# A change to a kernel

A Trainium2 kernel in raw Bass. Each change is traced through the code before it is run; then its result is given, and at the end why.

## The inputs

From the reference program:

~~~python
kernel_name = 'mk_conv_attn_hybrid_d4_conv_nchw512_r2_e3ce12'
~~~

The reference program's inputs, by name, type and shape:

~~~text
x: float32 [4, 256, 32, 32]
L0_conv_g_w: float32 [1, 256]
L0_conv_g_b: float32 [1]
L0_conv_theta_w: float32 [1, 256]
L0_conv_theta_b: float32 [1]
L0_conv_phi_w: float32 [1, 256]
L0_conv_phi_b: float32 [1]
L0_conv_w_w: float32 [256, 1]
L0_conv_w_b: float32 [256]
L0_conv_bn_gamma: float32 [256]
L0_conv_bn_beta: float32 [256]
L0_conv_bn_mean: float32 [256]
L0_conv_bn_var: float32 [256]
L0_conv_fc1_w: float32 [32, 256]
L0_conv_fc2_w: float32 [256, 32]
L1_conv_Wq: float32 [256, 256]
L1_conv_Wkv: float32 [512, 256]
L1_conv_Wo: float32 [256, 256]
L1_conv_bo: float32 [256]
L2_attn_ip_w: float32 [256, 256]
L2_attn_ip_b: float32 [256]
L2_attn_fw_ln_g: float32 [2, 256]
L2_attn_fw_ln_b: float32 [2, 256]
L2_attn_fw_slow_w: float32 [2, 776, 256]
L2_attn_fw_out_w: float32 [2, 256, 256]
L2_attn_ff_ln_g: float32 [256]
L2_attn_ff_ln_b: float32 [256]
L2_attn_ff_w1: float32 [1024, 256]
L2_attn_ff_b1: float32 [1024]
L2_attn_ff_w2: float32 [256, 1024]
L2_attn_ff_b2: float32 [256]
L2_ffn_input_patterns: float32 [1024, 256]
L2_ffn_process_input_weights: float32 [512, 1024]
L2_ffn_process_values: float32 [512, 128]
L2_ffn_output_input_weights: float32 [1024, 128]
L2_ffn_output_patterns: float32 [1024, 256]
L3_attn_w_qkv: float32 [256, 768]
L3_attn_conv_w: float32 [8, 8]
L3_attn_conv_b: float32 [8]
L3_attn_bn_gamma: float32 [8]
L3_attn_bn_beta: float32 [8]
L3_attn_w_out: float32 [256, 256]
L3_attn_b_out: float32 [256]
L3_ffn_w1: float32 [8, 256, 512]
L3_ffn_b1: float32 [8, 512]
L3_ffn_w2: float32 [8, 512, 256]
L3_ffn_b2: float32 [8, 256]
L3_ffn_wg: float32 [256, 8]
L3_ffn_bg: float32 [8]
~~~

## The kernel

This version passes the check below. Parts that the changes do not touch are left out, as marked.

~~~python
from contextlib import ExitStack
import concourse.bass as bass
from concourse import mybir
ALU = mybir.AluOpType
ACT = mybir.ActivationFunctionType
AX = mybir.AxisListType
F32 = mybir.dt.float32
P = 128
B, C, HW = 4, 256, 1024
T = B * HW
CH = C // P
GROUP = 512
NG = T // GROUP
TILE = 128
NT = T // TILE
HEADS, DH = 8, 32
# ... lines 17 to 24 left out
        self.eng, self.sem, self.n = eng, sem, 0
# ... lines 26 to 42 left out
class Core:
    def __init__(self, nc, ctx, d):
        self.nc, self.ctx, self.d, self.sems = nc, ctx, d, []
        self.X = self.sb("X", [P, CH, T])
# ... lines 47 to 52 stand in the diff
    def sb(self, name, shape, ctx=None):
        return (ctx or self.ctx).enter_context(self.nc.sbuf_tensor(name, shape, F32))
    def sem(self, name):
        self.sems.append(self.nc.alloc_semaphore(name=name))
        return self.sems[-1]
# ... lines 58 to 64 left out
    def const(self, name, lo=0, hi=P):
        return self.K[lo:hi, CONST[name], :]
    def load_table(self, act, func):
        act.activation(self.warm[:, self.warmed:self.warmed + 1], self.K[:, 0, 0:1], func)
# ... lines 69 to 87 stand in the diff
    W = 14
    R = 32
    with ExitStack() as ctx:
        sb = lambda n, s: k.sb(n, s, ctx)
        rep = sb("c_rep", [P, 3, CH, P])
        rep_b = sb("c_rep_b", [P, 3])
        fc1 = sb("c_fc1", [P, CH, R])
        fc2 = sb("c_fc2", [R, C])
        wv = sb("c_wv", [P, CH, C])
        wo = sb("c_wo", [P, CH, C])
# ... lines 98 to 119 left out
        s_w, s_map, s_th, s_pool, s_fc1, s_hid, s_fc2, s_exp, s_gst, s_gavg, s_gvar, s_gsd, s_pg, s_joint = (
# ... lines 121 to 140 stand in the diff
                        for q in range(3):
# ... lines 142 to 159 left out
                def average(b):
                    pe.wait_ge(s_gst, b + 1)
                    at = 16 + 2 * CH * b
                    pe.matmul(bank[6][:, at:at + 2 * CH], k.const("gn_avg"), gs[:, b, :],
# ... lines 164 to 169 stand in the diff
                    squeeze(b - 1)
                    average(b - 2)
                squeeze(B - 1)
# ... lines 173 to 178 stand in the diff
                    for o in range(CH):
                        for n in range(2):
                            for h in range(CH):
                                mm = pe.matmul(bank[base + 2 * o + n][:, 0:2 * W * W],
                                               w[:, h, P * o:P * o + P],
                                               src[:, h, 2 * n:2 * n + 2, :].rearrange("p b w -> p (b w)"),
                                               start=(h == 0), stop=(h == CH - 1))
# ... lines 186 to 192 stand in the diff
                    act.wait_ge(s_map, b + 1)
# ... lines 194 to 225 left out
            @block.vector
# ... lines 227 to 232 stand in the diff
                own.done(dve.tensor_tensor(inv[:, 1, :], inv[:, 0, :], vec("bn_gamma"), ALU.mult))
                own.done(dve.tensor_tensor(inv[:, 2, :], inv[:, 1, :], vec("w_w"), ALU.mult))
                own.done(dve.tensor_scalar(inv[:, 2, :], inv[:, 2, :], 1.0 / HW, None, ALU.mult))
# ... lines 236 to 242 stand in the diff
                        own.done(dve.scalar_tensor_tensor(J[:, :], bank[3 * n + 1][:, :], rep_b[:, 1:2],
# ... lines 244 to 320 left out
                            last = dve.tensor_tensor(v, v, o, ALU.add)
# ... lines 322 to 328 stand in the diff
        sq = k.sb(f"{name}_sq", [P, SET, CH, GROUP], ctx)
# ... lines 330 to 343 stand in the diff
            @block.tensor
            def _(pe):
                def mean(g):
# ... lines 347 to 400 left out
            def _(dve):
# ... lines 402 to 425 left out
                for g in range(SET, NG):
# ... lines 427 to 445 stand in the diff
        quarter = lambda j: slice(32 * j, 32 * j + 32)
        part = lambda j: slice(HALF * (j % 2), HALF * (j % 2) + HALF)
        pair = lambda j: slice(64 * (j // 2), 64 * (j // 2) + 64)
# ... lines 449 to 464 stand in the diff
                    for h in range(CH):
                        mm = pe.matmul(bank[o], w[:, h, P * o:P * o + P], to[:, h, GROUP * g:GROUP * g + GROUP],
                                       start=(h == 0), stop=(h == CH - 1))
                    mm.then_inc(s_mm, 1)
# ... lines 469 to 492 left out
                def spread_roots(s):
                    pe.wait_ge(s_rstd, s + 1)
                    if s:
                        pe.wait_ge(s_out, 2 * s)
                    for j in (0, 2, 1, 3):
                        mm = pe.matmul(bank[6 + j // 2][:, part(j)],
# ... lines 499 to 518 stand in the diff
            def _(act):
                k.load_table(act, ACT.Sqrt)
                act.wait_ge(s_eps, 1)
# ... lines 522 to 542 left out
                if shift is not None:
                    act.wait_ge(s_shift, NG * CH)
            @block.vector
            def _(dve):
                def take(g, o):
# ... lines 548 to 554 stand in the diff
                    if add:
                        dve.scalar_tensor_tensor(ap, bank[o], k.vec(bias, o) if bias else 0.0, ap,
                                                 ALU.add, ALU.add).then_inc(s_ev, 1)
# ... lines 558 to 575 left out
                for t in range(NS + 2):
# ... lines 577 to 587 left out
                    if t >= 2:
# ... lines 589 to 614 stand in the diff
                            if f >= 4:
                                pe.wait_ge(s_relu, i * 2 * FT + u * FT + f - 3)
                            for h in range(CH):
                                mm = pe.matmul(bank[f % 4][:, :], w1[:, h, P * f:P * f + P],
                                               H[:, h, bass.ds(i * 2 * GROUP + u * GROUP, GROUP)],
                                               start=(h == 0), stop=(h == CH - 1))
                            mm.then_inc(s_up, 1)
                        pe.wait_ge(s_relu, i * 2 * FT + (u + 1) * FT)
                        pe.wait_ge(s_out, i * 4 + 2 * u + 2)
                        for o in range(CH):
                            for f in range(FT):
                                mm = pe.matmul(bank[4 + 2 * u + o][:, :], w2[:, f, P * o:P * o + P],
                                               hid[:, u, f, :], start=(f == 0), stop=(f == FT - 1))
# ... lines 628 to 634 stand in the diff
                            act.wait_ge(s_up, i * 2 * FT + u * FT + f + 1)
                            act.activation(hid[:, u, f, :], bank[f % 4][:, :], ACT.Relu,
                                           bias=b1[:, f:f + 1]).then_inc(s_relu, 1)
            @block.vector
            def _(dve):
                k.credit(dve, s_out, 4)
                with dve.Fori(0, NG // 2) as i:
                    for u in range(2):
                        for o in range(CH):
                            dve.wait_ge(s_down, i * 4 + 2 * u + o + 1)
                            to = Y[:, o, bass.ds(i * 2 * GROUP + u * GROUP, GROUP)]
                            dve.scalar_tensor_tensor(to, bank[4 + 2 * u + o][:, :], k.vec("ff_b2", o), to,
                                                     ALU.add, ALU.add).then_inc(s_out, 1)
                            dve.wait_ge(s_out, i * 4 + 2 * u + o + 5)
                            sum_to = k.X[:, o, bass.ds(i * 2 * GROUP + u * GROUP, GROUP)]
                            dve.tensor_tensor(sum_to, sum_to, to, ALU.add).then_inc(s_x, 1)
# ... lines 651 to 664 stand in the diff
# ... lines 665 to 667 left out
        tr = sb("tr", [P, 3, 2, TILE])
        compact = lambda n: sb(n, [P, HEADS, DH])
        l8, l8t, bg, loff, z1, z2, tt, z3, l2 = (compact(n) for n in "l8 l8t bg loff z1 z2 tt z3 l2".split())
        qm = sb("qm", [P, HEADS, DH])
# ... lines 672 to 675 left out
        r0, rk = sb("r0", [P, HEADS, 2, DH]), sb("rk", [P, HEADS, 2, DH])
# ... lines 677 to 685 stand in the diff
# ... lines 686 to 688 left out
        place = lambda g, j: 4 * (j % 2) + 2 * g + j // 2
# ... lines 690 to 703 left out
# ... lines 704 to 710 stand in the diff
                    if inv:
                        sp.wait_ge(s_qm, v + 1)
                        sp.dma_start(there(v, 2), qm[:, :, :].rearrange("p h j -> p (h j)")).then_inc(s_om, 16)
# ... lines 714 to 752 left out
            def _(pe):
# ... lines 754 to 823 left out
                def body(i, new, inv, sol, rec):
# ... lines 825 to 917 left out
                    if new:
# ... lines 919 to 925 stand in the diff
                def spread(to, of, scale, sig, at=rows):
# ... lines 927 to 985 left out
            def _(dve):
# ... lines 987 to 1091 left out
                        solved(s)
# ... lines 1093 to 1114 stand in the diff
    NJ = LANES * (EACH + max(SET_OUT))
    lane = lambda j: j % LANES
    turn_of = lambda j: j // LANES - SET_OUT[lane(j)]
    real = lambda j: 0 <= j < NJ and 0 <= turn_of(j) < EACH
    layer = lambda j: turn_of(j) % 3
# ... lines 1120 to 1130 stand in the diff
        total = sb("total", [P, LANES, 2])
# ... lines 1132 to 1139 left out
        at = sb("at", [P, 2]); mine = sb("mine", [P, 2, 8]); best = sb("best", [P, 2, 8]); kth = sb("kth", [P, 2, 2])
# ... lines 1141 to 1149 stand in the diff
# ... lines 1150 to 1169 left out
        middle = lambda l: 2 * LAYERS[l][1] - 1 - LAYERS[l][0]
# ... lines 1171 to 1183 stand in the diff
                def begin(j):
                    pool.wait_ge(s_g, n_act(j - 1, 1))
# ... lines 1186 to 1220 left out
            def _(pe):
# ... lines 1222 to 1273 left out
                def to_result(s):
# ... lines 1275 to 1280 left out
                    pe.wait_ge(s_tc, n_turn(s, 1))
                    for h in range(CH):
                        for c in range(N_OUT // P):
                            mm = pe.matmul(bank[2][:, 2 * TILE * h:2 * TILE * h + 2 * TILE], w_out[:, c, P * h:P * h + P],
# ... lines 1285 to 1294 stand in the diff
                            scores(s, 1)
# ... lines 1296 to 1461 left out
        def _(pe):
            for u in range(2):
                mm = pe.matmul(k.bank[0][0:1, 0:1], unsure[:, u:u + 1], k.const("one")[:, 0:1], start=(u == 0),
                               stop=(u == 1))
            mm.then_inc(s_sum, 1)
        @block.vector
        def _(dve):
            dve.wait_ge(s_sum, 1)
            dve.tensor_copy(flag[:, :], k.bank[0][0:1, 0:1]).then_inc(s_flag, 1)
            dve.wait_ge(s_flag, 1)
@stage
def search_stage(k, H):
    nc, d = k.nc, k.d
    TAKEN = -(2.0 ** 100)
    N_IN, N_PROC, N_OUT, D_PV = 1024, 512, 1024, 128
    K_IN, K_PROC, K_OUT = 128, 64, 128
    with ExitStack() as ctx:
        sb = lambda n, s: k.sb(f"ps_{n}", s, ctx)
        w_in = sb("w_in", [P, CH, N_IN])
        w_proc = sb("w_proc", [P, N_IN // P, N_PROC])
        w_val = sb("w_val", [P, N_PROC // P, D_PV])
        w_oi = sb("w_oi", [P, N_OUT])
        w_out = sb("w_out", [P, N_OUT // P, C])
        stage = sb("stage", [P, CH, TILE])
# ... lines 1486 to 1488 left out
        ex = sb("ex", [P, N_PROC]); tot = sb("tot", [P, 2])
# ... lines 1490 to 1494 left out
        with nc.Block() as block:
            @block.sync
            def _(sp):
                for to, n in ((w_in, "pt_in"), (w_proc, "pt_proc"), (w_val, "pt_val"), (w_out, "pt_out")):
                    sp.dma_start(to[:, :, :], d[n]).then_inc(s_w, 16)
                sp.dma_start(w_oi[:, :], d["pt_oi"]).then_inc(s_w, 16)
            @block.gpsimd
            def _(pool):
                with pool.Fori(0, NT) as i:
                    pool.wait_ge(s_a, i + 1)
                    pool.tensor_copy(stage[:, :, :], H[:, :, bass.ds(i * TILE, TILE)]).then_inc(s_staged, 1)
# ... lines 1506 to 1552 left out
            def _(act):
                flat = lambda ap: ap.rearrange("p b n -> p (b n)")
                k.credit(act, s_go, 1)
                with act.Fori(0, NT) as i:
                    act.wait_ge(s_a, i + 2)
                    act.activation(acts[:, :], flat(psum[:, 0:2, :]), ACT.Gelu).then_inc(s_g, 1)
                    act.wait_ge(s_t, i + 1)
                    act.activation(flat(keptT[:, :, :]), flat(psum[:, 2:4, :]), ACT.Copy).then_inc(s_tc, 1)
                    act.wait_ge(s_p, i + 1)
                    act.activation(acts[:, 0:N_PROC], bank[4], ACT.Gelu).then_inc(s_gp, 1)
                    act.wait_ge(s_top, i + 1)
                    act.activation(ex[:, :], acts[:, 0:N_PROC], ACT.Exp, bias=top[:, 0:1]).then_inc(s_ex, 1)
                    act.wait_ge(s_tp, i + 1)
                    act.activation(flat(keptT[:, 0:4, :]), bank[5], ACT.Copy).then_inc(s_tpc, 1)
                    act.wait_ge(s_ag, i + 1)
                    act.activation(agg[:, :], bank[6][:, 0:TILE], ACT.Copy).then_inc(s_agc, 1)
                    act.wait_ge(s_o, i + 1)
                    act.activation(acts[:, :], flat(psum[:, 0:2, :]), ACT.Gelu).then_inc(s_go, 1)
                    act.wait_ge(s_to, i + 1)
                    act.activation(flat(keptT[:, :, :]), flat(psum[:, 2:4, :]), ACT.Copy).then_inc(s_toc, 1)
            @block.vector
            def _(dve):
# ... lines 1575 to 1583 left out
                with dve.Fori(0, NT) as i:
# ... lines 1585 to 1602 left out
                    dve.wait_ge(s_y, i + 1)
                    dve.tensor_copy(H[:, :, bass.ds(i * TILE, TILE)],
# ... lines 1605 to 1611 stand in the diff
    NB = HW // QB
    MT = HW // P
    NPAIR = HEADS // 2
    TI = NB * NQ
# ... lines 1616 to 1626 stand in the diff
        qd = sb("qd", [P, 2, NPAIR, 2, QT_])
        ex = sb("ex", [P, 2, HW])
        nm = sb("nm", [P, 2]); rsum = sb("rsum", [P, 2]); rinv = sb("rinv", [P, 2])
        mix = sb("mix", [P, 2, HEADS * QT_])
        Aq = sb("Aq", [P, 2, HW])
# ... lines 1632 to 1648 stand in the diff
        flat2 = lambda ap: ap.rearrange("p b n -> p (b n)")
# ... lines 1650 to 1662 stand in the diff
                    sp.dma_start(to, zero[:, :].unsqueeze(1).broadcast_to(to.shape)).then_inc(s_zeroed, 16)
                sp.wait_ge(s_zeroed, 16 * len(rows_in))
            @block.gpsimd
            def _(pool):
                def masked(b, i, u):
                    pool.wait_ge(s_s, b * TI + i + 1)
                    src = q[:, :, bass.ds(i * QT_, QT_)].unsqueeze(2).broadcast_to([P, NPAIR, 2, QT_])
                    pool.tensor_tensor(qd[:, u, :, :, :], src,
                                       qmask[:, :, :].unsqueeze(1).broadcast_to([P, NPAIR, 2, QT_]),
                                       ALU.mult).then_inc(s_qd, 1)
                def weights(b, i, u):
                    pool.wait_ge(s_rinv, b * TI + i + 1)
# ... lines 1675 to 1681 stand in the diff
                    pool.wait_ge(s_v, b + 1)
                    pool.tensor_copy(hb[:, :, :], H[:, :, bass.ds(b * HW, HW)]).then_inc(s_hb, 1)
                    pool.wait_ge(s_q_act, b * 8 + 8)
                    pool.wait_ge(s_q_dve, b * 8 + 8)
# ... lines 1686 to 1691 left out
                    for u in range(2):
# ... lines 1693 to 1699 stand in the diff
                with pe.Fori(0, B) as b:
                    def project():
                        pe.wait_ge(s_hb, b + 1)
# ... lines 1703 to 1849 left out
# ... lines 1850 to 1856 stand in the diff
                dve.wait_ge(s_run, 1)
                with dve.Fori(0, B) as b:
                    def maxima(i, u):
                        dve.wait_ge(s_s, b * TI + i + 3)
# ... lines 1861 to 1938 left out
                for h in range(CH):
                    for b in range(B):
                        to = H[:, h, HW * b:HW * b + HW]
# ... lines 1942 to 1948 stand in the diff
    NH = 2
    TPH = NT // NH
    NS = TPH * 2 + E
    S = NS * NH
    I32, U32 = mybir.dt.int32, mybir.dt.uint32
    rows_out = [nc.dram_tensor(f"ex_rows_out{hh}", (NS * P, C), F32).ap() for hh in range(NH)]
    with ExitStack() as ctx:
# ... lines 1956 to 1964 stand in the diff
        mask = sb("mask", [P, NH, TPH, E])
        ping = sb("ping", [P, TPH, E]); pong = sb("pong", [P, TPH, E])
        over = sb("over", [P, E, TPH])
        cnt = sb("cnt", [P, 4, E]); past = sb("past", [P, NS, E]); ends = sb("ends", [P, NS]); place = sb("place", [P, TPH])
        owner = ctx.enter_context(nc.sbuf_tensor("ex_owner", [P, S], I32))
        at = ctx.enter_context(nc.sbuf_tensor("ex_at", [P, 2, NT], U32))
        gate = sb("gate", [P, 2, NT])
        m1 = sb("m1", [P, TPH]); gs = sb("gs", [P, TPH])
        xs = sb("xs", [P, 4, C]); xt = sb("xt", [P, 2, CH, P])
# ... lines 1974 to 1982 stand in the diff
        s_x, s_st, s_got = ([k.sem(f"s_ex_{n}{r}") for r in range(4)] for n in ("x", "st", "got"))
        bank = k.bank
        NJ = NS // 4
        def home(i):
            if i < TPH:
                return tok[:, i, :]
            return H[:, (i - TPH) // 8, C * ((i - TPH) % 8):C * ((i - TPH) % 8) + C]
# ... lines 1990 to 1998 stand in the diff
                def load(hh, s, r):
                    sp.dma_start(xs[:, r, :], rows_in[hh][bass.ds(s * P, P), :]).then_inc(s_x[r], 16)
# ... lines 2001 to 2003 left out
                for hh in range(NH):
# ... lines 2005 to 2011 left out
                    with sp.Fori(1, NJ) as j:
                        for r in range(4):
                            sp.wait_ge(s_xt, j * 4 + (hh * NS + r - 3))
                            load(hh, j * 4 + r, r)
# ... lines 2016 to 2021 stand in the diff
                    pool.wait_ge(s_place, hh + 1)
                    for i in range(TPH * hh, TPH * hh + TPH):
                        pool.wait_ge(s_ttc, i + 1)
# ... lines 2025 to 2040 left out
                for i in range(TPH, NT):
                    pool.wait_ge(s_acc, TPH if i < TPH + 4 else i - 3)
# ... lines 2043 to 2049 stand in the diff
                            t = (hh * 4 + q) * 512
# ... lines 2051 to 2138 left out
            def _(act):
                for hh in range(NH):
                    act.wait_ge(s_lt, hh + 1)
                    act.activation(lt[:, hh, :], bank[4 + hh], ACT.Copy).then_inc(s_ltc, 1)
                for hh in range(NH):
                    act.wait_ge(s_sub, hh + 1)
                    act.activation(ge[:, TPH * hh:TPH * hh + TPH, :], cmp_[:, :, :], ACT.Exp).then_inc(s_exp, 1)
                    for i in range(TPH * hh, TPH * hh + TPH):
                        act.wait_ge(s_tt, i + 1)
                        act.activation(home(i), bank[i % 4][:, 0:C], ACT.Copy).then_inc(s_ttc, 1)
                act.wait_ge(s_wz, 64)
                act.wait_ge(s_place, 2)
                with act.Fori(0, S // 2) as j:
                    for u in range(2):
                        s = j * 2 + u
                        e = act.value_load(owner[0:1, bass.ds(s, 1)], min_val=0, max_val=E - 1)
                        act.wait_ge(s_turn, s + 1)
                        for f in range(FT):
                            last = act.activation(ht[:, u, f, :], bank[4 + u][:, P * f:P * f + P], ACT.Relu,
                                                  bias=b1[:, bass.ds(e, 1), f])
                        last.then_inc(s_relu, 1)
# ... lines 2160 to 2166 stand in the diff
                    l, g, m = lg[:, mine, :], ge[:, mine, :], mask[:, hh, :, :]
                    dve.wait_ge(s_lg, hh + 1)
# ... lines 2169 to 2287 left out
                        add(i - 1)
# ... lines 2289 to 2331 stand in the diff
    same = lambda n: i // n == j // n
# ... lines 2333 to 2387 left out
    num = np.stack([np.arange(8), np.arange(8) + 0.5])
# ... lines 2389 to 2409 left out
    num = np.concatenate([np.arange(16) * 128, np.arange(40)])
# ... lines 2411 to 2426 left out
~~~

## The check

Each version is built for the chip and then run in the instruction-level simulator with its race detector on. The run must end, and the outputs must be finite and agree with the reference within bounds. A version can fail by a data race, a semaphore race, a deadlock, NaN or inf, wrong values, a read of memory that it has not written, or a refusal by the build. The simulator fills memory that was never written with NaN and refuses most reads of bytes that still belong to an earlier tile.

## Change 1, to the kernel above

~~~diff
--- before.py
+++ after.py
@@ -47,6 +47,7 @@
         self.K = self.sb("K", [P, len(CONST), P])
         self.V = self.sb("V", [P, len(VEC), CH])
         self.warm = self.sb("warm", [P, 32])
+        self.dense_w = self.sb("dense_w", [P, CH, C])
         self.warmed = 0
         self.psum = ctx.enter_context(nc.psum_tensor("psum", [P, 8, 512], F32))
         self.bank = [self.psum[:, i, :] for i in range(8)]
@@ -69,19 +70,11 @@
         self.warmed += 1
     def vec(self, name, half):
         return self.V[:, VEC[name], half:half + 1]
-@stage
-def load_stage(k):
-    nc, d = k.nc, k.d
-    s = k.sem("s_loaded")
-    with nc.Block() as block:
-        @block.sync
-        def _(sp):
-            sp.dma_start(k.K[:, :, :], d["const"]).then_inc(s, 16)
-            sp.dma_start(k.V[:, :, :], d["vec"]).then_inc(s, 16)
-            for h in range(CH):
-                sp.dma_start(k.X[:, h, :].rearrange("p (b n) -> p b n", b=B),
-                             d["x"][:, P * h:P * h + P, :].rearrange("b p n -> p b n")).then_inc(s, 16)
-            sp.wait_ge(s, 16 * (2 + CH))
+def load_ahead(sp, sem, ahead):
+    for to, there in ahead:
+        sp.dma_start(to, there).then_inc(sem, 16)
+    if ahead:
+        sp.wait_ge(sem, 16 * len(ahead))
 @stage
 def conv_stage(k):
     nc, d, X = k.nc, k.d, k.X
@@ -121,20 +114,33 @@
             k.sem("s_c_" + n) for n in "w map th pool fc1 hid fc2 exp gst gavg gvar gsd pg joint".split())
         s_var, s_std, s_vps, s_vm, s_ops, s_om, s_dch = (
             k.sem("s_c_" + n) for n in "var std vps vm ops om dch".split())
+        s_const, s_fc, s_attn = (k.sem("s_c_" + n) for n in "const fc attn".split())
+        s_x = [k.sem(f"s_c_x{b}") for b in range(B)]
         bank = k.bank
         with nc.Block() as block:
             @block.sync
             def _(sp):
+                def image(b):
+                    for h in range(CH):
+                        sp.dma_start(X[:, h, b * HW:b * HW + HW], d["x"][b, P * h:P * h + P, :]).then_inc(s_x[b], 16)
                 sp.dma_start(rep[:, :, :, :], d["rep"]).then_inc(s_w, 16)
+                image(0)
                 sp.dma_start(rep_b[:, :], d["rep_b"]).then_inc(s_w, 16)
-                sp.dma_start(fc1[:, :, :], d["fc1"]).then_inc(s_w, 16)
-                sp.dma_start(fc2[:, :], d["fc2"]).then_inc(s_w, 16)
-                sp.dma_start(wv[:, :, :], d["wv"]).then_inc(s_w, 16)
-                sp.dma_start(wo[:, :, :], d["wo"]).then_inc(s_w, 16)
+                sp.dma_start(k.V[:, :, :], d["vec"]).then_inc(s_const, 16)
+                sp.dma_start(k.K[:, :, :], d["const"]).then_inc(s_const, 16)
+                image(1)
+                sp.dma_start(fc1[:, :, :], d["fc1"]).then_inc(s_fc, 16)
+                sp.dma_start(fc2[:, :], d["fc2"]).then_inc(s_fc, 16)
+                image(2)
+                image(3)
+                sp.dma_start(wv[:, :, :], d["wv"]).then_inc(s_attn, 16)
+                sp.dma_start(wo[:, :, :], d["wo"]).then_inc(s_attn, 16)
+                sp.wait_ge(s_const, 32)
             @block.tensor
             def _(pe):
-                pe.wait_ge(s_w, 96)
+                pe.wait_ge(s_w, 32)
                 def maps(b):
+                    pe.wait_ge(s_x[b], 16 * CH)
                     if b:
                         pe.wait_ge(s_joint, b)
                     for n in range(2):
@@ -164,6 +170,8 @@
                               start=True, stop=True).then_inc(s_gavg, 1)
                 maps(0)
                 maps(1)
+                pe.wait_ge(s_fc, 32)
+                pe.wait_ge(s_const, 32)
                 squeeze(0)
                 for b in range(2, B):
                     maps(b)
@@ -173,6 +181,7 @@
                 average(B - 2)
                 average(B - 1)
                 pe.wait_ge(s_pg, B)
+                pe.wait_ge(s_attn, 32)
                 for src, w, sig, base, ready in ((pg, wv, s_vps, 0, None), (vm, wo, s_ops, 4, s_vm)):
                     if ready is not None:
                         pe.wait_ge(ready, 4)
@@ -186,7 +195,7 @@
                             mm.then_inc(sig, 1)
             @block.scalar
             def _(act):
-                act.wait_ge(s_w, 96)
+                act.wait_ge(s_w, 32)
                 act.wait_ge(s_var, 1)
                 act.activation(inv[:, 1, :], inv[:, 0, :], ACT.Sqrt).then_inc(s_std, 1)
                 def take(b):
@@ -227,6 +236,7 @@
             def _(dve):
                 own = Steps(dve, s_dch)
                 vec = lambda n: k.V[:, VEC[n], :]
+                dve.wait_ge(s_const, 32)
                 dve.tensor_scalar(inv[:, 0, :], vec("bn_var"), EPS, None, ALU.add).then_inc(s_var, 1)
                 dve.wait_ge(s_std, 1)
                 own.done(dve.reciprocal(inv[:, 0, :], inv[:, 1, :]))
@@ -236,7 +246,7 @@
                 own.done(dve.tensor_tensor(inv[:, 3, :], vec("w_b"), vec("bn_mean"), ALU.subtract))
                 own.done(dve.tensor_tensor(inv[:, 3, :], inv[:, 3, :], inv[:, 1, :], ALU.mult))
                 own.done(dve.tensor_tensor(inv[:, 3, :], inv[:, 3, :], vec("bn_beta"), ALU.add))
-                dve.wait_ge(s_w, 96)
+                dve.wait_ge(s_w, 32)
                 def joint(b):
                     dve.wait_ge(s_th, b + 1)
                     for n in range(2):
@@ -322,7 +332,7 @@
                 last.then_inc(s_dch, 1)
                 dve.wait_ge(s_dch, own.n + 1)
 @stage
-def norm_stage(k, name, src, dst, gain=None, shift=None):
+def norm_stage(k, name, src, dst, gain=None, shift=None, ahead=()):
     nc = k.nc
     SET = NG // 2
     with ExitStack() as ctx:
@@ -330,14 +340,17 @@
         std = k.sb(f"{name}_std", [P, 2, GROUP], ctx)
         rstd = k.sb(f"{name}_rstd", [P, 2, GROUP], ctx)
         eps = k.sb(f"{name}_eps", [P, 1], ctx)
-        s_eps, s_mean, s_cen, s_sq, s_msq, s_std, s_rstd, s_bc, s_out, s_shift = (
-            k.sem(f"s_{name}_{n}") for n in "eps mean cen sq msq std rstd bc out shift".split())
+        s_eps, s_mean, s_cen, s_sq, s_msq, s_std, s_rstd, s_bc, s_out, s_shift, s_next = (
+            k.sem(f"s_{name}_{n}") for n in "eps mean cen sq msq std rstd bc out shift next".split())
         bank = k.bank
         at = lambda ap, g: ap[:, :, GROUP * g:GROUP * g + GROUP]
         both = lambda ap: ap.unsqueeze(1).broadcast_to([P, CH, GROUP])
         quarter = lambda j: slice(32 * j, 32 * j + 32)
         wide = lambda g: bank[4 + g % SET]
         with nc.Block() as block:
+            @block.sync
+            def _(sp):
+                load_ahead(sp, s_next, ahead)
             @block.gpsimd
             def _(pool):
                 pool.memset(eps[:, :], EPS).then_inc(s_eps, 1)
@@ -427,19 +440,19 @@
                     scale(g)
                 dve.wait_ge(s_out, NG)
 @stage
-def dense_norm_stage(k, name, dst, to, w_dram=None, bias=None, add=None, gain=None, shift=None):
+def dense_norm_stage(k, name, dst, to, dense=True, bias=None, add=None, gain=None, shift=None, ahead=()):
     nc = k.nc
     NS, HALF = NG // 2, GROUP // 2
+    w = k.dense_w
     with ExitStack() as ctx:
-        w = k.sb(f"{name}_w", [P, CH, C], ctx)
         sq = k.sb(f"{name}_sq", [P, 2, CH, GROUP], ctx)
         mrow = k.sb(f"{name}_mrow", [P, 2, HALF], ctx)
         std = k.sb(f"{name}_std", [P, 2, HALF], ctx)
         rstd = k.sb(f"{name}_rstd", [P, 2, HALF], ctx)
         eps = k.sb(f"{name}_eps", [P, 1], ctx)
-        s_w, s_eps, s_mm, s_ev, s_mq, s_mrow, s_bm, s_cen, s_sq, s_msq, s_std, s_rstd, s_br, s_out, s_shift = (
+        s_next, s_eps, s_mm, s_ev, s_mq, s_mrow, s_bm, s_cen, s_sq, s_msq, s_std, s_rstd, s_br, s_out, s_shift = (
             k.sem(f"s_{name}_{n}")
-            for n in "w eps mm ev mq mrow bm cen sq msq std rstd br out shift".split())
+            for n in "next eps mm ev mq mrow bm cen sq msq std rstd br out shift".split())
         bank = k.bank
         at = lambda ap, g: ap[:, :, GROUP * g:GROUP * g + GROUP]
         both = lambda ap: ap.unsqueeze(1).broadcast_to([P, CH, GROUP])
@@ -449,16 +462,14 @@
         with nc.Block() as block:
             @block.sync
             def _(sp):
-                if w_dram is not None:
-                    sp.dma_start(w[:, :, :], w_dram).then_inc(s_w, 16)
-                    sp.wait_ge(s_w, 16)
+                load_ahead(sp, s_next, ahead)
             @block.gpsimd
             def _(pool):
                 pool.memset(eps[:, :], EPS).then_inc(s_eps, 1)
             @block.tensor
             def _(pe):
-                def dense(g, o):
-                    if w_dram is None or g >= NG:
+                def multiply(g, o):
+                    if not dense or g >= NG:
                         return
                     if g:
                         pe.wait_ge(s_ev, 2 * (g - 1) + o + 1)
@@ -499,20 +510,18 @@
                                        k.const("ident")[pair(j), 32 * j:32 * j + 1].broadcast_to([64, P]),
                                        rstd[pair(j), s % 2, :], start=True, stop=True)
                     mm.then_inc(s_br, 1)
-                if w_dram is not None:
-                    pe.wait_ge(s_w, 16)
                 pe.wait_ge(s_eps, 1)
                 for t in range(NS + 2):
-                    dense(2 * t, 0)
+                    multiply(2 * t, 0)
                     if 1 <= t <= NS:
                         means(t - 1)
-                    dense(2 * t, 1)
+                    multiply(2 * t, 1)
                     if 1 <= t <= NS:
                         spread_means(t - 1)
                     if t >= 2:
                         spread_roots(t - 2)
-                    dense(2 * t + 1, 0)
-                    dense(2 * t + 1, 1)
+                    multiply(2 * t + 1, 0)
+                    multiply(2 * t + 1, 1)
                     if 1 <= t <= NS:
                         squares(t - 1)
             @block.scalar
@@ -548,7 +557,7 @@
                     if g >= NG:
                         return
                     ap = at(dst, g)[:, o, :]
-                    if w_dram is None:
+                    if not dense:
                         dve.tensor_tensor(ap, ap, at(to, g)[:, o, :], ALU.add).then_inc(s_ev, 1)
                         return
                     dve.wait_ge(s_mm, 2 * g + o + 1)
@@ -589,26 +598,21 @@
                         scale(2 * t - 3)
                 dve.wait_ge(s_out, NG)
 @stage
-def ffn_stage(k, H, Y):
-    nc, d = k.nc, k.d
+def ffn_stage(k, H, Y, weights, ahead):
+    nc = k.nc
+    w1, w2, b1 = weights
     FF = 1024
     FT = FF // P
     with ExitStack() as ctx:
-        w1 = k.sb("ff_w1", [P, CH, FF], ctx)
-        w2 = k.sb("ff_w2", [P, FT, C], ctx)
-        b1 = k.sb("ff_b1", [P, FT], ctx)
         hid = k.sb("ff_hid", [P, 2, FT, GROUP], ctx)
-        s_w, s_up, s_relu, s_down, s_out, s_x = (k.sem(f"s_ff_{n}") for n in "w up relu down out x".split())
+        s_next, s_up, s_relu, s_down, s_out, s_x = (k.sem(f"s_ff_{n}") for n in "next up relu down out x".split())
         bank = k.bank
         with nc.Block() as block:
             @block.sync
             def _(sp):
-                sp.dma_start(w1[:, :, :], d["ff_w1"]).then_inc(s_w, 16)
-                sp.dma_start(w2[:, :, :], d["ff_w2"]).then_inc(s_w, 16)
-                sp.dma_start(b1[:, :], d["ff_b1"]).then_inc(s_w, 16)
+                load_ahead(sp, s_next, ahead)
             @block.tensor
             def _(pe):
-                pe.wait_ge(s_w, 48)
                 with pe.Fori(0, NG // 2) as i:
                     for u in range(2):
                         for f in range(FT):
@@ -628,7 +632,6 @@
                             mm.then_inc(s_down, 1)
             @block.scalar
             def _(act):
-                act.wait_ge(s_w, 48)
                 with act.Fori(0, NG // 2) as i:
                     for u in range(2):
                         for f in range(FT):
@@ -651,14 +654,13 @@
                 dve.wait_ge(s_out, 2 * NG + 4)
                 dve.wait_ge(s_x, 2 * NG)
 @stage
-def fast_weight_stage(k, layer, H):
+def fast_weight_stage(k, layer, H, w, ahead):
     nc, d = k.nc, k.d
     n_ = f"fw{layer}"
     QKN = 2 * C
     LEN = TILE // B
     with ExitStack() as ctx:
         sb = lambda n, s: k.sb(f"{n_}_{n}", s, ctx)
-        w = sb("w", [P, CH, 3 * C + HEADS])
         stage = sb("stage", [P, CH, TILE])
         mx = sb("mx", [P, 16]); sm = sb("sm", [P, 16]); rs = sb("rs", [P, 16])
         dif = sb("dif", [P, QKN]); ex = sb("ex", [P, QKN])
@@ -677,9 +679,9 @@
         pu = sb("pu", [P, HEADS, DH]); pk = sb("pk", [P, C]); pkt = sb("pkt", [P, C])
         U = sb("U", [P, HEADS, DH])
         M = sb("M", [P, 2, 2, 2, DH])
-        names = ("w staged pj0 pj1 dif exp qk tr trc ga gb bg l8 qm lo t l2 tt z nt y r0 ap rk pu pt ptc "
+        names = ("next staged pj0 pj1 dif exp qk tr trc ga gb bg l8 qm lo t l2 tt z nt y r0 ap rk pu pt ptc "
                  "o ra u ui m fin hold okk oq om late zero in zx go dch").split()
-        (s_w, s_staged, s_pj0, s_pj1, s_dif, s_exp, s_qk, s_tr, s_trc, s_ga, s_gb, s_bg, s_l8, s_qm, s_lo,
+        (s_next, s_staged, s_pj0, s_pj1, s_dif, s_exp, s_qk, s_tr, s_trc, s_ga, s_gb, s_bg, s_l8, s_qm, s_lo,
          s_t, s_l2, s_tt, s_z, s_nt, s_y, s_r0, s_ap, s_rk, s_pu, s_pt, s_ptc,
          s_o, s_ra, s_u, s_ui, s_m, s_fin, s_hold, s_okk, s_oq, s_om, s_late, s_zero, s_in, s_zx, s_go, s_dch) = (k.sem(f"s_{n_}_{n}") for n in names)
         bank, psum = k.bank, k.psum
@@ -704,7 +706,7 @@
         with nc.Block() as block:
             @block.sync
             def _(sp):
-                sp.dma_start(w[:, :, :], d[f"slow{layer}"]).then_inc(s_w, 16)
+                load_ahead(sp, s_next, ahead)
                 there = lambda i, n: away[bass.ds(i, 1), :, n, :].rearrange("o p c -> p (o c)")
                 def body(i, new, inv, sol, rec):
                     v, s = i - 1, i - 2
@@ -919,7 +921,6 @@
                         pe.wait_ge(s_ga, i + 1)
                         pe.sem_inc(s_go, 1)
                         gram(1, s_gb)
-                pe.wait_ge(s_w, 16)
                 bodies(body, pe)
             @block.scalar
             def _(act):
@@ -1093,22 +1094,26 @@
                 dve.memset(M[:, :, :, :, :].rearrange("p b s g e -> p (b s g e)"), 0.0).then_inc(s_m, 1)
                 bodies(body, dve, own.clear)
 def fast_weight_layer(k, H):
+    d = k.d
     with ExitStack() as ctx:
         Y = k.sb("Y", [P, CH, T], ctx)
-        norm_stage(k, "ln2", k.X, H)
-        dense_norm_stage(k, "ip", Y, H, k.d["ip"], bias="ip_b", gain="fw_g0", shift="fw_b0")
-        fast_weight_stage(k, 0, H)
-        dense_norm_stage(k, "fo0", Y, H, k.d["fo0"], add=True, gain="ff_g", shift="ff_b")
-        ffn_stage(k, H, Y)
+        slow = k.sb("fw_w", [P, CH, 3 * C + HEADS], ctx)
+        w1, w2, b1 = k.sb("ff_w1", [P, CH, 1024], ctx), k.sb("ff_w2", [P, 8, C], ctx), k.sb("ff_b1", [P, 8], ctx)
+        norm_stage(k, "ln2", k.X, H, ahead=[(k.dense_w[:, :, :], d["ip"])])
+        dense_norm_stage(k, "ip", Y, H, bias="ip_b", gain="fw_g0", shift="fw_b0", ahead=[(slow[:, :, :], d["slow0"])])
+        fast_weight_stage(k, 0, H, slow, ahead=[(k.dense_w[:, :, :], d["fo0"])])
+        dense_norm_stage(k, "fo0", Y, H, add=True, gain="ff_g", shift="ff_b",
+                         ahead=[(w1[:, :, :], d["ff_w1"]), (w2[:, :, :], d["ff_w2"]), (b1[:, :], d["ff_b1"])])
+        ffn_stage(k, H, Y, (w1, w2, b1), ahead=[(slow[:, :, :], d["slow1"])])
         norm_stage(k, "lnf1", Y, H, "fw_g1", "fw_b1")
-        fast_weight_stage(k, 1, H)
-    dense_norm_stage(k, "fo1", k.X, H, k.d["fo1"], add=True)
+        fast_weight_stage(k, 1, H, slow, ahead=[(k.dense_w[:, :, :], d["fo1"])])
 @stage
-def pattern_stage(k, H, unsure):
+def pattern_stage(k, H, unsure, weights):
     nc, d = k.nc, k.d
     FAR = 2.0 ** 100
-    N_IN, N_PROC, N_OUT, D_PV = 1024, 512, 1024, 128
+    N_IN, N_PROC, N_OUT = 1024, 512, 1024
     LAYERS = ((N_IN, 128, 2), (N_PROC, 64, 2), (N_OUT, 128, 3))
+    w_in, w_proc, w_val, w_oi, w_out = weights
     LANES = 4
     SET_OUT = (2, 1, 0, 2)
     EACH = 3 * NT // 2 // LANES
@@ -1120,11 +1125,6 @@
     tile = lambda j, u: 2 * (LANES * (turn_of(j) // 3) + lane(j)) + u
     with ExitStack() as ctx:
         sb = lambda n, s: k.sb(f"pt_{n}", s, ctx)
-        w_in = sb("w_in", [P, CH, N_IN])
-        w_proc = sb("w_proc", [P, N_IN // P, N_PROC])
-        w_val = sb("w_val", [P, N_PROC // P, D_PV])
-        w_oi = sb("w_oi", [P, N_OUT])
-        w_out = sb("w_out", [P, N_OUT // P, C])
         start = sb("start", [P, 3, 2, 6])
         num = sb("num", [P, 2, 8])
         acts = sb("acts", [P, LANES, 2, N_IN])
@@ -1141,9 +1141,9 @@
         edge = sb("edge", [P, 2]); here = sb("here", [P, 2, 7]); ties = sb("ties", [P, 2, 8]); doubt = sb("doubt", [P, 2, 8])
         top = sb("top", [P, 2]); ex = sb("ex", [P, 2, N_PROC]); tot = sb("tot", [P, 2, 2])
         agg = sb("agg", [P, 2, TILE])
-        (s_w, s_num, s_a, s_g, s_k, s_t, s_tc, s_ag, s_agc, s_y, s_yc, s_cnt, s_begun, s_trial, s_top, s_ex,
+        (s_num, s_a, s_g, s_k, s_t, s_tc, s_ag, s_agc, s_y, s_yc, s_cnt, s_begun, s_trial, s_top, s_ex,
          s_dch, s_pch) = (k.sem(f"s_pt_{n}") for n in (
-             "w num a g k t tc ag agc y yc cnt begun trial top ex dch pch").split())
+             "num a g k t tc ag agc y yc cnt begun trial top ex dch pch").split())
         bank, psum = k.bank, k.psum
         flat = lambda ap: ap.rearrange("p b n -> p (b n)")
         FIRST, IN, PROC, OUT = -1, 0, 1, 2
@@ -1171,13 +1171,8 @@
         with nc.Block() as block:
             @block.sync
             def _(sp):
-                sp.dma_start(w_in[:, :, :], d["pt_in"]).then_inc(s_w, 16)
                 sp.dma_start(start[:, :, :, :], d["pt_start"]).then_inc(s_num, 16)
                 sp.dma_start(num[:, :, :], d["pt_num"]).then_inc(s_num, 16)
-                sp.wait_ge(s_w, 16)
-                for to, n in ((w_proc, "pt_proc"), (w_val, "pt_val"), (w_out, "pt_out")):
-                    sp.dma_start(to[:, :, :], d[n]).then_inc(s_w, 16)
-                sp.dma_start(w_oi[:, :], d["pt_oi"]).then_inc(s_w, 16)
             @block.gpsimd
             def _(pool):
                 own = Steps(pool, s_pch)
@@ -1285,10 +1280,7 @@
                                            keptT[:, c, :, :].rearrange("p u t -> p (u t)"), start=(c == 0),
                                            stop=(c == N_OUT // P - 1))
                     mm.then_inc(s_y, 1)
-                pe.wait_ge(s_w, 16)
                 for s in SLOTS:
-                    if s == LANES * min(SET_OUT) + 5:
-                        pe.wait_ge(s_w, 80)
                     if turned(s) == FIRST:
                         if makes(s):
                             scores(s, 0)
@@ -1605,7 +1597,7 @@
                                     bank[7][:, 0:CH * TILE].rearrange("p (h t) -> p h t", h=CH)).then_inc(s_x, 1)
                 dve.wait_ge(s_x, NT)
 @stage
-def head_mixing_stage(k, H, rows_in):
+def head_mixing_stage(k, H, rows_in, weights, ahead):
     nc, d = k.nc, k.d
     QT_, QB = 16, 128
     NQ = QB // QT_
@@ -1616,11 +1608,7 @@
     SCALE = float(DH) ** -0.5
     with ExitStack() as ctx:
         sb = lambda n, s: k.sb(f"hm_{n}", s, ctx)
-        w = sb("w", [P, CH, 2 * C])
-        wq = sb("wq", [P, CH, NPAIR, 64])
-        wcol = sb("wcol", [P, HEADS])
-        wrow = sb("wrow", [P, CH, HEADS])
-        qmask = sb("qmask", [P, 2, QT_])
+        w, wq, wcol, wrow, qmask, cbcol, lane = weights
         kron = sb("kron", [P, HEADS, QT_])
         hb = sb("hb", [P, CH, HW])
         q = sb("q", [P, NPAIR, HW]); kt = sb("kt", [P, NPAIR, 512]); v = sb("v", [P, MT, C])
@@ -1632,17 +1620,15 @@
         A = sb("A", [P, MT, HEADS, QB])
         junk = sb("junk", [P, HW])
         ssq = sb("ssq", [P, B * TI]); ssum = sb("ssum", [P, 1])
-        cbcol = sb("cbcol", [P, 1])
-        lane = sb("lane", [P, CH, P])
         sums = sb("sums", [P, 1])
         plus = sb("plus", [P, HW])
         hsum = sb("hsum", [P, B, CH])
         st = sb("st", [P, 8, CH]); toff = sb("toff", [P, CH, B])
         zero = sb("zero", [P, C])
         s_zero, s_zeroed = k.sem("s_hm_zero"), k.sem("s_hm_zeroed")
-        names = ("w kron hb q q_act q_dve k k_ev v v_ev hs vs qd s nm ex rinv mix aq cp sq run t ac pv pv_ev "
+        names = ("next kron hb q q_act q_dve k k_ev v v_ev hs vs qd s nm ex rinv mix aq cp sq run t ac pv pv_ev "
                  "tot var sd dch pch").split()
-        (s_w, s_kron, s_hb, s_q, s_q_act, s_q_dve, s_k, s_k_ev, s_v, s_v_ev, s_hs, s_vs, s_qd, s_s, s_nm, s_ex, s_rinv,
+        (s_next, s_kron, s_hb, s_q, s_q_act, s_q_dve, s_k, s_k_ev, s_v, s_v_ev, s_hs, s_vs, s_qd, s_s, s_nm, s_ex, s_rinv,
          s_mix, s_aq, s_cp, s_sq, s_run, s_t, s_ac, s_pv, s_pv_ev, s_tot, s_var, s_sd, s_dch, s_pch) = (
              k.sem(f"s_hm_{n}") for n in names)
         bank, psum = k.bank, k.psum
@@ -1650,13 +1636,7 @@
         with nc.Block() as block:
             @block.sync
             def _(sp):
-                sp.dma_start(wq[:, :, :, :], d["hm_wq"]).then_inc(s_w, 16)
-                sp.dma_start(w[:, :, :], d["hm_w"]).then_inc(s_w, 16)
-                sp.dma_start(wcol[:, :], d["hm_wcol"]).then_inc(s_w, 16)
-                sp.dma_start(wrow[:, :, :], d["hm_wrow"]).then_inc(s_w, 16)
-                sp.dma_start(qmask[:, :, :], d["hm_qmask"]).then_inc(s_w, 16)
-                sp.dma_start(cbcol[:, :], d["hm_cbcol"]).then_inc(s_w, 16)
-                sp.dma_start(lane[:, :, :], d["hm_lane"]).then_inc(s_w, 16)
+                load_ahead(sp, s_next, ahead)
                 sp.wait_ge(s_zero, 1)
                 for half in rows_in:
                     to = half.rearrange("(n p) c -> p n c", p=P)
@@ -1675,7 +1655,6 @@
                     pool.tensor_tensor(mix[:, u, :], kron[:, :, :].rearrange("p g n -> p (g n)"),
                                        rinv[:, u:u + 1].broadcast_to([P, HEADS * QT_]), ALU.mult).then_inc(s_mix, 1)
                 pool.memset(zero[:, :], 0.0).then_inc(s_zero, 1)
-                pool.wait_ge(s_w, 112)
                 pool.wait_ge(s_kron, 1)
                 k.credit(pool, s_s, 2)
                 with pool.Fori(0, B) as b:
@@ -1693,7 +1672,6 @@
                         weights(b, TI - 2 + u, u)
             @block.tensor
             def _(pe):
-                pe.wait_ge(s_w, 112)
                 k.credit(pe, s_v, 1)
                 k.credit(pe, s_pv_ev, 2)
                 k.credit(pe, s_cp, 1)
@@ -1850,7 +1828,6 @@
             @block.vector
             def _(dve):
                 own = Steps(dve, s_pch)
-                dve.wait_ge(s_w, 112)
                 dve.tensor_tensor(kron[:, :, :], k.const("mkron").rearrange("p (g n) -> p g n", g=HEADS),
                                   wcol[:, :].unsqueeze(2).broadcast_to([P, HEADS, QT_]), ALU.mult).then_inc(s_kron, 1)
                 dve.memset(sums[:, :], 0.0).then_inc(s_run, 1)
@@ -1942,7 +1919,7 @@
                         own.mark(dve.tensor_scalar(to, to, st[:, 5, h:h + 1], toff[:, h, b:b + 1], ALU.mult, ALU.add))
                 own.sync()
 @stage
-def expert_stage(k, H, rows_in):
+def expert_stage(k, H, rows_in, weights, out):
     nc, d, X = k.nc, k.d, k.X
     E, F = 8, 512
     FT = F // P
@@ -1956,9 +1933,8 @@
         sb = lambda n, s: k.sb(f"ex_{n}", s, ctx)
         w1 = sb("w1", [P, E, CH, F]); w2 = sb("w2", [P, E, FT, C])
         b1 = sb("b1", [P, E, FT]); b2 = sb("b2", [P, E, C])
-        wg = sb("wg", [P, CH, 32]); lt = sb("lt", [P, NH, 512]); bg = sb("bg", [P, E])
-        num = sb("num", [P, TPH + NS])
-        before = sb("before", [P, P])
+        wg, bg, num, before = weights
+        lt = sb("lt", [P, NH, 512])
         tok = sb("tok", [P, TPH, C])
         lg = sb("lg", [P, NT, E]); ge = sb("ge", [P, NT, E])
         rank = sb("rank", [P, TPH, E]); cmp_ = sb("cmp", [P, TPH, E])
@@ -1974,9 +1950,9 @@
         hs = sb("hs", [P, 2, F]); ht = sb("ht", [P, 2, FT, P])
         ys = sb("ys", [P, 4, C])
         got = sb("got", [P, 4, 2, C]); acc = sb("acc", [P, 2, C])
-        names = ("w wz lt ltc lg sub exp mask pre place tt ttc sent0 sent1 xt xtc up h turn relu down y half acc fold "
+        names = ("wz stored lt ltc lg sub exp mask pre place tt ttc sent0 sent1 xt xtc up h turn relu down y half acc fold "
                  "out dch").split()
-        (s_w, s_wz, s_lt, s_ltc, s_lg, s_sub, s_exp, s_mask, s_pre, s_place, s_tt, s_ttc, s_sent0, s_sent1, s_xt,
+        (s_wz, s_stored, s_lt, s_ltc, s_lg, s_sub, s_exp, s_mask, s_pre, s_place, s_tt, s_ttc, s_sent0, s_sent1, s_xt,
          s_xtc, s_up, s_h, s_turn, s_relu, s_down, s_y, s_half, s_acc, s_fold, s_out, s_dch) = (
              k.sem(f"s_ex_{n}") for n in names)
         s_sent = (s_sent0, s_sent1)
@@ -1990,9 +1966,6 @@
         with nc.Block() as block:
             @block.sync
             def _(sp):
-                for to, n in ((wg[:, :, :], "ex_wg"), (bg[:, :], "ex_bg"), (num[:, :], "ex_num"),
-                              (before[:, :], "ex_before")):
-                    sp.dma_start(to, d[n]).then_inc(s_w, 16)
                 for to, n in ((b2[:, :, :], "ex_b2"), (b1[:, :, :], "ex_b1"), (w1[:, :, :, :], "ex_w1"),
                               (w2[:, :, :, :], "ex_w2")):
                     sp.dma_start(to, d[n]).then_inc(s_wz, 16)
@@ -2016,6 +1989,12 @@
                             keep(hh, j * 4 + (r - 4), r)
                 for r in range(4):
                     keep(NH - 1, NS - 4 + r, r)
+                parts = [(b, 0, HW) for b in range(B - 1)] + [(B - 1, 0, HW // 2), (B - 1, HW // 2, HW)]
+                for b, lo, hi in parts:
+                    sp.wait_ge(s_out, (b * HW + hi) // P + 1)
+                    for h in range(CH):
+                        sp.dma_start(out[b, P * h:P * h + P, lo:hi], X[:, h, b * HW + lo:b * HW + hi]).then_inc(s_stored, 16)
+                sp.wait_ge(s_stored, 16 * CH * len(parts))
             @block.gpsimd
             def _(pool):
                 for hh in range(NH):
@@ -2043,7 +2022,6 @@
                     gather(i, i % 4)
             @block.tensor
             def _(pe):
-                pe.wait_ge(s_w, 64)
                 def logits(hh):
                     for h in range(CH):
                         for q in range(4):
@@ -2160,7 +2138,6 @@
             @block.vector
             def _(dve):
                 own = Steps(dve, s_dch)
-                dve.wait_ge(s_w, 64)
                 wide = lambda ap: ap.unsqueeze(2).broadcast_to([P, TPH, E])
                 def route(hh):
                     mine = slice(TPH * hh, TPH * hh + TPH)
@@ -2289,43 +2266,51 @@
                 add(NT - 1)
                 dve.wait_ge(s_out, NT + 1)
 def pattern_layer(k, H):
+    d = k.d
     with ExitStack() as ctx:
         unsure = k.sb("unsure", [P, 2], ctx)
         flag = ctx.enter_context(k.nc.sbuf_tensor("flag", [1, 1], mybir.dt.int32))
-        pattern_stage(k, H, unsure)
+        with ExitStack() as held:
+            sb = lambda n, s: k.sb(f"pt_{n}", s, held)
+            weights = (sb("w_in", [P, CH, 1024]), sb("w_proc", [P, 8, 512]), sb("w_val", [P, 4, 128]), sb("w_oi", [P, 1024]),
+                       sb("w_out", [P, 8, C]))
+            w_in, w_proc, w_val, w_oi, w_out = weights
+            dense_norm_stage(k, "fo1", k.X, H, add=True,
+                             ahead=[(w_in[:, :, :], d["pt_in"]), (w_proc[:, :, :], d["pt_proc"]),
+                                    (w_val[:, :, :], d["pt_val"]), (w_oi[:, :], d["pt_oi"]), (w_out[:, :, :], d["pt_out"])])
+            pattern_stage(k, H, unsure, weights)
         unsure_stage(k, unsure, flag)
         rows = k.nc.values_load(flag[:, :], min_val=0, max_val=2 ** 20)
         with k.nc.If(rows > 0):
             k.nc.all_engine_barrier()
             norm_stage(k, "ln3s", k.X, H)
             search_stage(k, H)
-    dense_norm_stage(k, "ln4", k.X, H)
-@stage
-def store_stage(k, out, src=None):
-    nc = k.nc
-    s = k.sem("s_stored")
-    src = k.X if src is None else src
-    with nc.Block() as block:
-        @block.sync
-        def _(sp):
-            for h in range(CH):
-                sp.dma_start(out[:, P * h:P * h + P, :].rearrange("b p n -> p b n"),
-                             src[:, h, :].rearrange("p (b n) -> p b n", b=B)).then_inc(s, 16)
-            sp.wait_ge(s, 16 * CH)
 def program(nc, d, out):
     with ExitStack() as ctx:
         k = Core(nc, ctx, d)
-        load_stage(k)
         conv_stage(k)
         H = k.sb("H", [P, CH, T])
         fast_weight_layer(k, H)
         pattern_layer(k, H)
         slots = NT + 8
         rows_in = [nc.dram_tensor(f"ex_rows_in{half}", (slots * P, C), F32).ap() for half in range(2)]
-        head_mixing_stage(k, H, rows_in)
-        dense_norm_stage(k, "ho", k.X, H, k.d["hm_out"], bias="b_out", add=True)
-        expert_stage(k, H, rows_in)
-        store_stage(k, out)
+        with ExitStack() as held:
+            sb = lambda n, s: k.sb(f"hm_{n}", s, held)
+            w, wq, wcol = sb("w", [P, CH, 2 * C]), sb("wq", [P, CH, HEADS // 2, 64]), sb("wcol", [P, HEADS])
+            wrow, qmask = sb("wrow", [P, CH, HEADS]), sb("qmask", [P, 2, 16])
+            cbcol, lane = sb("cbcol", [P, 1]), sb("lane", [P, CH, P])
+            dense_norm_stage(k, "ln4", k.X, H, dense=False,
+                             ahead=[(w[:, :, :], d["hm_w"]), (wq[:, :, :, :], d["hm_wq"]), (wcol[:, :], d["hm_wcol"]),
+                                    (wrow[:, :, :], d["hm_wrow"]), (qmask[:, :, :], d["hm_qmask"]),
+                                    (cbcol[:, :], d["hm_cbcol"]), (lane[:, :, :], d["hm_lane"])])
+            head_mixing_stage(k, H, rows_in, (w, wq, wcol, wrow, qmask, cbcol, lane),
+                              ahead=[(k.dense_w[:, :, :], d["hm_out"])])
+        wg, bg = k.sb("ex_wg", [P, CH, 32]), k.sb("ex_bg", [P, 8])
+        num, before = k.sb("ex_num", [P, NT // 2 + slots]), k.sb("ex_before", [P, P])
+        dense_norm_stage(k, "ho", k.X, H, bias="b_out", add=True,
+                         ahead=[(wg[:, :, :], d["ex_wg"]), (bg[:, :], d["ex_bg"]), (num[:, :], d["ex_num"]),
+                                (before[:, :], d["ex_before"])])
+        expert_stage(k, H, rows_in, (wg, bg, num, before), out)
 def constants():
     import numpy as np
     i, j = np.arange(P)[:, None], np.arange(P)[None, :]
~~~

### Trace

1. Hunks, in order.
- Core: new `dense_w` [P, 2, 256], held throughout.
- `load_stage` goes; `load_ahead(sp, sem, ahead)` comes in.
- conv: `s_w` falls from 96 to 32; new `s_const`, `s_fc`, `s_attn`, `s_x[0..3]`; X, K, V loads move here.
- `norm_stage`: `ahead`, `s_next`, a sync block.
- `dense_norm_stage`: `w = k.dense_w`, flag `dense`, function renamed `multiply`, `s_w` gone.
- ffn: w1, w2, b1 passed in; two waits removed.
- fast weight: `w` passed in; `s_w` replaced by `s_next`.
- `fast_weight_layer`: the new owner of the buffers; fo1 leaves it.
- pattern: five weights passed in; `s_w` and `D_PV` gone.
- head mixing: seven buffers passed in; waits for 112 gone.
- expert: wg, bg, num, before passed in; `s_w` gone; sp stores `out` under `s_out`, `s_stored`.
- `pattern_layer`, `program`: new scopes and order; `store_stage` removed.

2. conv counts. `s_w` receives 16 from `rep` and 16 from `rep_b`, total 32. Each `s_x[b]` receives two DMAs, 32 = `16 * CH`. `s_const`: vec and const, 32. `s_fc`: fc1, fc2, 32. `s_attn`: wv, wo, 32. Every wait is for the full total of its semaphore, which is the only value that the Trainium skill's DMA page accepts as proof of landing, since two DMAs sharing a semaphore may interleave their increments.

3. conv, who reads K and V first? DVE begins with `dve.wait_ge(s_const, 32)` before `vec("bn_var")`. ScalarE waits `s_w` 32, then `s_var` 1, and `s_var` is incremented by the DVE instruction after that wait, so ScalarE is behind both constant loads. PE runs `maps(0)`, `maps(1)`, then waits `s_fc` 32 and `s_const` 32 before `squeeze(0)`; `average`, which uses `k.const("gn_avg")`, comes later. The inside of `maps` is partly left out; its visible loop `for q in range(3)` matches `rep`'s three planes. wv and wo are read in the loop after `pe.wait_ge(s_attn, 32)`. No visible K or V read comes too early.

4. conv, X. `maps(0)` waits `s_x[0]`; `maps(2)` waits `s_x[2]`; `maps(3)` likewise. ScalarE's use of image b follows `s_map` b+1, and DVE's `joint(b)` follows `s_th` b+1; both descend from that PE wait. Does a DMA for image 3 overlap work on image 0? Columns are `b * HW` to `b * HW + HW`, so 3072 to 4095 against 0 to 1023: disjoint bytes. Shapes are [128, 1024] on both sides. Could the new waits form a cycle? sp waits on nothing before issuing all its DMAs; `maps(1)` needs `s_joint` 1, which needs DVE past `s_const`, met by DMA alone. No cycle.

5. sp in conv ends on `s_const` only. Are other loads still in flight at the block's end? PE has waited for totals of `s_w`, all `s_x`, `s_fc`, `s_attn`, so none remains.

6. `load_ahead`: n DMAs, then a wait for 16n. With `ahead=()` it issues nothing. Cases: ln2 1 (16), ip 1, fw0 1, fo0 3 (48), ffn 1, fw1 1, fo1 5 (80), ln4 7 (112), head mixing 1, ho 4 (64). lnf1 and ln3s are empty. The load is complete before sp leaves the stage. Stages pass data such as H to one another without shared semaphores, and each stage ends on its own final wait; the stage wrapper itself is left out.

7. `dense_w` life: ip loaded in ln2, read in "ip"; fo0 loaded in fast weight 0, read in "fo0"; fo1 loaded in fast weight 1, read in "fo1"; hm_out loaded in head mixing, read in "ho". ffn and lnf1 do not touch it. Between fo1 and the hm_out load comes ln4 with `dense=False`, whose `multiply` returns at once and whose evacuation takes the `not dense` add. Could a load overwrite weights still in use? Each overwriting stage follows the complete reading stage, so no. The 2 KiB shape equals the former `w`.

8. `slow`: slow0 loaded in "ip", read in fw0; slow1 loaded in ffn, after fw0; read in fw1. ffn's w1 [P, 2, 1024], w2 [P, 8, 256], b1 [P, 8] equal the removed declarations and land in "fo0". ScalarE's first ffn read of b1 is also behind `s_up`. In fast weight, sp now waits for `s_next` 16 before its bodies; that DMA depends on no engine, so this is only delay.

9. Moved call fo1: it needs X, H and `dense_w`. Y, slow, w1, w2 and b1 are released when `fast_weight_layer` ends; fo1 uses none. `held` closes after `pattern_stage`, and `search_stage` allocates its own weights. Pattern shapes: w_in 1024, w_proc 8 by 512, w_val 4 by 128, w_oi 1024, w_out 8 by 256; all equal the old ones. Its sp block retains `s_num` loads; PE's 16 and 80 waits went with their DMAs. Whether a left-out line still names `s_w`, `D_PV` or `w_dram` cannot be seen.

10. Head mixing: the unpack order `w, wq, wcol, wrow, qmask, cbcol, lane` equals the tuple passed. The inner `def weights(b, i, u)` is local to the pool function, so it does not hide the argument where it is unpacked. Each of the waits for 112 is covered by ln4's 112. kron still follows wcol, now loaded a stage earlier.

11. Expert names: wz, stored, lt, ltc to dch line up with the tuple. num is `NT // 2 + slots` = 16 + 40 = 56 = TPH + NS. `s_wz` still has four DMAs, 64.

12. Expert stores. Waits: b=0 hi=1024 gives 9; b=1 17; b=2 25; last image 29, then 33. DVE ends on `s_out` NT + 1 = 33, so 33 is reachable. Does 9 prove tiles 0 to 7? One increment per tile plus one extra makes 33; with the extra first, 9 means eight adds, and with it last, 9 means more. The line placing the extra is left out, as is `add`'s body; the calls `add(i - 1)` and `add(NT - 1)` go in tile order. Stored columns (0 to 1023 for b=0) are disjoint from later tiles' columns. `s_stored` gets 5 parts × 2 × 16 = 160, as waited.

13. Can sp's new waits block the adds? They come after the last `keep`, where sp formerly ended, so every load and keep that gathers need is already issued. No cycle closes.

14. Space in expert, bytes per partition. X, H, w1, w2: 131072. b1, b2: 8320. wg, bg, num, before: 1024. lt 4096, tok 16384. lg, ge 2048; rank, cmp 1024; mask, ping, pong, over 2560. cnt to place 1632; owner, at, gate, m1, gs 960. xs, xt, hs, ht, ys 18432; got, acc 10240. Sum 197792; warm 128 and dense_w 2048 give 199968. The Trainium skill's SBUF page gives about 208 KiB usable, leaving about 12,900 for K and V, about 25 planes of 512 bytes. `CONST`'s length is left out, so the total cannot be finished; growth is only 2 KiB here. In ffn: X, H, Y 98304, slow 6208, w1, w2, b1 16416, hid 32768, dense_w 2048, warm 128, about 156 thousand, well inside. Fast weight grows by about 18 KiB over a base of three 32 KiB buffers and mostly 1 to 3 KiB tiles; its total has left-out parts.

15. Weighing. No certain fault appears. Residual risks are the hidden plane count in K, and the position of the extra `s_out` increment. The riskiest new access is the early read of X by the output DMA; `sp.wait_ge(s_out, (b * HW + hi) // P + 1)` closes it, consistently with DVE's own final 33. The forecast is a pass.

Verdict before the run: it passes the check (chance of passing: 84 in 100).

### Result

The version failed with a data race.

~~~text
RaceCondition: Single-core race (core 0)
WRITE(hm_w) without proper synchronization with prior op READ(flag) which is Activation_sequencer instruction #3373, but this WRITE is only synchronized with Activation_sequencer instructions through #3371. The current op is SDMA packets on HWDGE queue of SP (qSPDynamicHW) engines 0,1,2,3,4,5,6,7,8,9,10,11,12,13,14,15 (#287 on engine 0).
Prior Instruction I-14051 : ACT TensorLoad out=[R[Activation_tmp_load_flag_14049]] in=[dt.int32@flag_set:[[1, 1], [1, 1]]] 
Current Instruction I-14619 :  SP DMACopy out=[dt.float32@hm_w_set:[[1024, 128], [1, 1024]]] in=[dt.float32@in_hm_w_set:[[1024, 128], [1, 1024]]] queue=qSPDynamicHW mode=Copy oob_is_err=True cce_op=AluOpType.bypass single_packet=False ant_dge_precooked=True  update:S[s_ln4_next]+=16
~~~

## Trying a fix

The message sets a write of `hm_w`, instruction I-14619 on SP's DMA queue, against ScalarE's sequencer read of `flag`, I-14051 (#3373). SP is ordered only behind #3371. `k.nc.values_load(flag[:, :], ...)` reads `flag` after `unsure_stage`; the printed barrier stands inside `If(rows > 0)`, so a skipped branch gives none. `pattern_layer` then frees `flag`, and `program` allocates `hm_w`, which the race shows reaching those bytes. The change's `ahead` for "ln4" lets SP write there at once; the old "ln4" had no DMA. A repair must either order each reader before SP or keep the bytes. Holding `flag` in `k.ctx`, before `unsure`, ends the reuse for all engines and keeps last-in-first-out release. No other printed sequencer load has its source freed before a later load ahead.

~~~diff
--- before.py
+++ after.py
@@ -2269,6 +2269,6 @@
     d = k.d
     with ExitStack() as ctx:
+        flag = k.ctx.enter_context(k.nc.sbuf_tensor("flag", [1, 1], mybir.dt.int32))
         unsure = k.sb("unsure", [P, 2], ctx)
-        flag = ctx.enter_context(k.nc.sbuf_tensor("flag", [1, 1], mybir.dt.int32))
         with ExitStack() as held:
             sb = lambda n, s: k.sb(f"pt_{n}", s, held)
~~~

With `flag` held in `k.ctx`, neither `hm_w` nor any later tensor can share its bytes, so this race cannot recur whichever branch runs. The cost is one four-byte value plus padding beside every later stage; the failing version already passed the build, so only a nearly full stage would be refused. The larger risk is a second fault in the parts not yet simulated, such as the output stores behind `s_out`. A pass is likely. Chance of passing: 84 in 100.

The patched version passed the check.

The pass confirms that holding `flag` in `k.ctx` removes the race, and that the build still fits with the extra value held; the patched version was not run on a chip. The patch cures the fault: the bytes that ln4's loads write are no longer the ones that `values_load` reads. It adds no wait and keeps the whole change, giving up only one four-byte value plus padding for the later stages.

## Why change 1 failed

The deciding rule is the one the race detector applies: a write into reused bytes must be ordered after every engine's earlier accesses to them, a sequencer's register load included. SP's own load of `flag` orders nothing for Activation.

Before the change `hm_w` was loaded one stage later, after the whole ln4 stage, whose end likely supplied the order.

A chip is exposed too: the Trainium skill's architecture page says engines run in parallel and meet only through semaphores, so a late Activation load could read weight bits and branch differently.

The trace in hindsight. Step 9 followed the scopes of `fast_weight_layer` and `held` but never the outer `ctx` of `pattern_layer`, which holds `flag`. No step visited `values_load(flag[:, :], ...)`. Step 6 leaned on "each stage ends on its own final wait", but this read follows `unsure_stage`, and no printed wait reports that Activation's sequencer has done it. Step 10 checked the order of the `hm_w` tuple and the total of 112, but not whose bytes the new allocation reuses.

The printed lines had enough to raise the question: `flag` in `ctx`, its load after the last inner stage that always runs, and `hm_w` the first SBUF buffer that `program` allocates once `ctx` has closed. Step 15 ranked the output store as the riskiest access; the ln4 load into freed space was riskier.

The conv counts, the expert sum of 197792 bytes and the 56-element `num` recount correctly.

To carry over. When a change moves a DMA earlier or changes where its destination is allocated, list every freed tensor whose bytes the destination may take, and check that each engine's accesses to them, sequencer register loads included, are ordered before that DMA.
